# Deeper software pipelining of the first layer-norm phase: order of the Vector-engine steps and the wait before the power step

A Trainium2 kernel in raw Bass, reviewed for correctness before it was run.

## The reference

~~~python
import numpy as np
import jax
import jax.numpy as jnp
def _softmax(x, axis=-1):
    return jax.nn.softmax(x, axis=axis)
def _gelu(x):
    return jax.nn.gelu(x, approximate=True)
def _silu(x):
    return jax.nn.silu(x)
def _sigmoid(x):
    return jax.nn.sigmoid(x)
def _layernorm(x, axis=-1, eps=1e-05):
    m = jnp.mean(x, axis=axis, keepdims=True)
    v = jnp.var(x, axis=axis, keepdims=True)
    return (x - m) / jnp.sqrt(v + eps)
def _scatter_add(tgt, idx, src, axis=0):
    return tgt.at[idx].add(src)
def _segment_sum(src, seg, n):
    return jax.ops.segment_sum(src, seg, n)
kernel_name = 'mk_seq_preln_d1_jaxref_r8_15c86d'
def setup_inputs(seed: int=0):
    np.random.seed(seed)
    _w = jnp.asarray
    def _L0_attn_setup():
        import jax, jax.numpy as jnp
        import numpy as np
        DIM = 128
        DIM_INNER = 192
        BATCH = 4
        SEQ = 512
        def log_g(x):
            return jnp.where(x >= 0, jnp.log(jax.nn.relu(x) + 0.5), -jax.nn.softplus(-x))
        def associative_scan_log(log_coeffs, log_values):
            a_star = jnp.cumsum(log_coeffs, axis=1)
            log_h0_plus_b = jax.lax.cumlogsumexp(log_values - a_star, axis=1)
            return a_star + log_h0_plus_b
        def _reference_tuple_inner(x, W_hg, b_hg, W_out, b_out, h0):
            seq_len = x.shape[1]
            hg = jnp.einsum('bsd,ed->bse', x, W_hg) + b_hg
            hidden, gate = jnp.split(hg, 2, axis=-1)
            log_coeffs = -jax.nn.softplus(gate)
            log_z = -jax.nn.softplus(-gate)
            log_values = log_z + log_g(hidden)
            prev_log_hidden = jnp.broadcast_to(log_g(h0)[None, None, :], (x.shape[0], 1, h0.shape[0]))
            log_values = jnp.concatenate([prev_log_hidden, log_values], axis=1)
            log_coeffs = jnp.pad(log_coeffs, ((0, 0), (1, 0), (0, 0)))
            log_out = associative_scan_log(log_coeffs, log_values)
            out = jnp.exp(log_out[:, -seq_len:])
            next_hidden = out[:, -1:]
            next_log_hidden = log_out[:, -1:]
            y = jnp.einsum('bsd,ed->bse', out, W_out) + b_out
            return (y, next_hidden, next_log_hidden)
        key = jax.random.key(seed)
        ks = jax.random.split(key, 6)
        s_in = 1.0 / np.sqrt(DIM)
        s_out = 1.0 / np.sqrt(DIM_INNER)
        return {'x': jax.random.normal(ks[0], (BATCH, SEQ, DIM), jnp.float32), 'W_hg': jax.random.normal(ks[1], (2 * DIM_INNER, DIM), jnp.float32) * s_in, 'b_hg': jnp.zeros((2 * DIM_INNER,), jnp.float32), 'W_out': jax.random.normal(ks[2], (DIM, DIM_INNER), jnp.float32) * s_out, 'b_out': jnp.zeros((DIM,), jnp.float32), 'h0': jax.random.normal(ks[3], (DIM_INNER,), jnp.float32)}
    _L0_attn_in = _L0_attn_setup()
    def _L0_ffn_setup():
        import jax, jax.numpy as jnp
        import numpy as np
        B, S, D, H, E, F, K = (2, 128, 128, 16, 8, 512, 2)
        EPS = 1e-05
        def _layernorm(x, g, b):
            mu = jnp.mean(x, axis=-1, keepdims=True)
            var = jnp.mean(jnp.square(x - mu), axis=-1, keepdims=True)
            return (x - mu) * jax.lax.rsqrt(var + EPS) * g + b
        key = jax.random.key(seed)
        ks = jax.random.split(key, 12)
        w = lambda k, shape: jax.random.normal(k, shape, dtype=jnp.float32) * 0.02
        return {'x': jax.random.normal(ks[0], (B, S, D), dtype=jnp.float32), 'ln1_g': jnp.ones((D,), jnp.float32), 'ln1_b': jnp.zeros((D,), jnp.float32), 'ln2_g': jnp.ones((D,), jnp.float32), 'ln2_b': jnp.zeros((D,), jnp.float32), 'Wq': w(ks[1], (D, D)), 'Wk': w(ks[2], (D, D)), 'Wv': w(ks[3], (D, D)), 'Wo': w(ks[4], (D, D)), 'Wg': w(ks[5], (D, E)), 'W1': w(ks[6], (E, D, F)), 'b1': jnp.zeros((E, F), jnp.float32), 'W2': w(ks[7], (E, F, D)), 'b2': jnp.zeros((E, D), jnp.float32)}
    _L0_ffn_in = _L0_ffn_setup()
    _d = {'L0_attn_x': _L0_attn_in['x'], 'L0_attn_W_hg': _L0_attn_in['W_hg'], 'L0_attn_b_hg': _L0_attn_in['b_hg'], 'L0_attn_W_out': _L0_attn_in['W_out'], 'L0_attn_b_out': _L0_attn_in['b_out'], 'L0_attn_h0': _L0_attn_in['h0'], 'L0_ffn_ln1_g': _L0_ffn_in['ln1_g'], 'L0_ffn_ln1_b': _L0_ffn_in['ln1_b'], 'L0_ffn_ln2_g': _L0_ffn_in['ln2_g'], 'L0_ffn_ln2_b': _L0_ffn_in['ln2_b'], 'L0_ffn_Wq': _L0_ffn_in['Wq'], 'L0_ffn_Wk': _L0_ffn_in['Wk'], 'L0_ffn_Wv': _L0_ffn_in['Wv'], 'L0_ffn_Wo': _L0_ffn_in['Wo'], 'L0_ffn_Wg': _L0_ffn_in['Wg'], 'L0_ffn_W1': _L0_ffn_in['W1'], 'L0_ffn_b1': _L0_ffn_in['b1'], 'L0_ffn_W2': _L0_ffn_in['W2'], 'L0_ffn_b2': _L0_ffn_in['b2']}
    _x0 = _d['L0_attn_x']
    _d['L0_attn_x'] = jax.random.normal(jax.random.fold_in(jax.random.key(seed), 1), (32, 256, 128), dtype=_x0.dtype)
    del _x0
    return _d
def reference(L0_attn_x, L0_attn_W_hg, L0_attn_b_hg, L0_attn_W_out, L0_attn_b_out, L0_attn_h0, L0_ffn_ln1_g, L0_ffn_ln1_b, L0_ffn_ln2_g, L0_ffn_ln2_b, L0_ffn_Wq, L0_ffn_Wk, L0_ffn_Wv, L0_ffn_Wo, L0_ffn_Wg, L0_ffn_W1, L0_ffn_b1, L0_ffn_W2, L0_ffn_b2):
    def _L0_attn_ref(x, W_hg, b_hg, W_out, b_out, h0):
        import jax, jax.numpy as jnp
        import numpy as np
        DIM = 128
        DIM_INNER = 192
        BATCH = 4
        SEQ = 512
        def log_g(x):
            return jnp.where(x >= 0, jnp.log(jax.nn.relu(x) + 0.5), -jax.nn.softplus(-x))
        def associative_scan_log(log_coeffs, log_values):
            a_star = jnp.cumsum(log_coeffs, axis=1)
            log_h0_plus_b = jax.lax.cumlogsumexp(log_values - a_star, axis=1)
            return a_star + log_h0_plus_b
        def _reference_tuple_inner(x, W_hg, b_hg, W_out, b_out, h0):
            seq_len = x.shape[1]
            hg = jnp.einsum('bsd,ed->bse', x, W_hg) + b_hg
            hidden, gate = jnp.split(hg, 2, axis=-1)
            log_coeffs = -jax.nn.softplus(gate)
            log_z = -jax.nn.softplus(-gate)
            log_values = log_z + log_g(hidden)
            prev_log_hidden = jnp.broadcast_to(log_g(h0)[None, None, :], (x.shape[0], 1, h0.shape[0]))
            log_values = jnp.concatenate([prev_log_hidden, log_values], axis=1)
            log_coeffs = jnp.pad(log_coeffs, ((0, 0), (1, 0), (0, 0)))
            log_out = associative_scan_log(log_coeffs, log_values)
            out = jnp.exp(log_out[:, -seq_len:])
            next_hidden = out[:, -1:]
            next_log_hidden = log_out[:, -1:]
            y = jnp.einsum('bsd,ed->bse', out, W_out) + b_out
            return (y, next_hidden, next_log_hidden)
        return _reference_tuple_inner(x, W_hg, b_hg, W_out, b_out, h0)[0]
    def _L0_ffn_ref(x, ln1_g, ln1_b, ln2_g, ln2_b, Wq, Wk, Wv, Wo, Wg, W1, b1, W2, b2):
        import jax, jax.numpy as jnp
        import numpy as np
        B, S, D, H, E, F, K = (2, 128, 128, 16, 8, 512, 2)
        EPS = 1e-05
        def _layernorm(x, g, b):
            mu = jnp.mean(x, axis=-1, keepdims=True)
            var = jnp.mean(jnp.square(x - mu), axis=-1, keepdims=True)
            return (x - mu) * jax.lax.rsqrt(var + EPS) * g + b
        Bb, Ss, Dd = x.shape
        Dh = Dd // H
        h = _layernorm(x, ln1_g, ln1_b)
        q = (h @ Wq).reshape(Bb, Ss, H, Dh)
        k = (h @ Wk).reshape(Bb, Ss, H, Dh)
        v = (h @ Wv).reshape(Bb, Ss, H, Dh)
        scores = jnp.einsum('bqhd,bkhd->bhqk', q, k) / jnp.sqrt(jnp.float32(Dh))
        attn = jax.nn.softmax(scores, axis=-1)
        ctx = jnp.einsum('bhqk,bkhd->bqhd', attn, v).reshape(Bb, Ss, Dd)
        x = x + ctx @ Wo
        m = _layernorm(x, ln2_g, ln2_b)
        xt = m.reshape(-1, Dd)
        T = xt.shape[0]
        probs = jax.nn.softmax(xt @ Wg, axis=-1)
        wts, idx = jax.lax.top_k(probs, K)
        wts = wts / jnp.sum(wts, axis=-1, keepdims=True)
        h1 = jax.nn.gelu(jnp.einsum('td,edf->etf', xt, W1) + b1[:, None, :])
        ye = jnp.einsum('etf,efd->etd', h1, W2) + b2[:, None, :]
        sel = ye[idx, jnp.arange(T)[:, None], :]
        moe_out = jnp.sum(wts[..., None] * sel, axis=1).reshape(Bb, Ss, Dd)
        return x + moe_out
    x = L0_attn_x
    x = x + _L0_attn_ref(_layernorm(x, axis=-1), L0_attn_W_hg, L0_attn_b_hg, L0_attn_W_out, L0_attn_b_out, L0_attn_h0)
    x = x + _L0_ffn_ref(_layernorm(x, axis=-1), L0_ffn_ln1_g, L0_ffn_ln1_b, L0_ffn_ln2_g, L0_ffn_ln2_b, L0_ffn_Wq, L0_ffn_Wk, L0_ffn_Wv, L0_ffn_Wo, L0_ffn_Wg, L0_ffn_W1, L0_ffn_b1, L0_ffn_W2, L0_ffn_b2)
    return x
_drawn_inputs = setup_inputs
def setup_inputs(seed=0):
    import zlib
    import numpy as np
    out = dict(_drawn_inputs(seed))
    spreads = {'L0_attn_b_hg': (0.0, 0.1),
     'L0_attn_b_out': (0.0, 0.1),
     'L0_ffn_ln1_g': (1.0, 0.6),
     'L0_ffn_ln1_b': (0.0, 0.8),
     'L0_ffn_ln2_g': (1.0, 0.6),
     'L0_ffn_ln2_b': (0.0, 0.8),
     'L0_ffn_b1': (0.0, 0.8),
     'L0_ffn_b2': (0.0, 0.28)}
    factors = {'L0_attn_h0': 3.165,
     'L0_ffn_Wq': 8.0,
     'L0_ffn_Wk': 8.0,
     'L0_ffn_Wv': 3.4,
     'L0_ffn_Wo': 3.972,
     'L0_ffn_W1': 3.478,
     'L0_ffn_W2': 3.185}
    for name, (base, spread) in spreads.items():
        noise = np.random.default_rng([zlib.crc32(name.encode()), seed]).standard_normal(out[name].shape)
        drawn = base * np.exp(spread * noise) if base else spread * noise
        out[name] = jnp.asarray(drawn.astype(out[name].dtype))
    for name, factor in factors.items():
        out[name] = (out[name] * factor).astype(out[name].dtype)
    return out
~~~

## The kernel before

This version passed the check below.

Parts that the change does not touch are left out, as marked.

~~~python
from contextlib import ExitStack
import numpy as np
import concourse.bass as bass
from concourse import mybir
ALU = mybir.AluOpType
ACT = mybir.ActivationFunctionType
AX = mybir.AxisListType
F32 = mybir.dt.float32
F16 = mybir.dt.float16
I32 = mybir.dt.int32
U32 = mybir.dt.uint32
P = 128
D = 128
NB, SL = 32, 256
T = NB * SL
NT = T // P
NG = NT // 4
NO = NT // 8
DI = 192
HC = DI // 2
HK = 64
NCH = DI // HK
H, DH = 16, 8
NE, F = 8, 512
FC = F // P
BS = 256
# ... lines 27 to 33 left out
NBLK = BLK0[-1]
HN, HBLK = TILE0[1], BLK0[1]
EPS = 1e-5
MUL = 32.0
BIG = 3.0e38
C_ID = 0
C_TRI = C_ID + P
C_KEY = C_TRI + P
C_END = C_KEY + NE
# ... lines 43 to 51 left out
def layer_kernel(nc, x, w_hg, b_hg, w_out, b_out, h0, g1, be1, g2, be2, wq, wk, wv, wo, wg, w1, b1,
# ... lines 53 to 55 left out
    xs = nc.dram_tensor("expert_in", (NBLK * BS, 2 * D), F16, kind="Internal").ap()
    ys = nc.dram_tensor("expert_out", (NBLK * BS, D), F32, kind="Internal").ap()
    hl_dram = nc.dram_tensor("qk_parts", (NB, P, 4, SL), F16, kind="Internal").ap()
    ctx = ExitStack()
    with ctx:
        def sb(name, shape, dt=F32):
            return ctx.enter_context(nc.sbuf_tensor(name, shape, dt))
        def sem(name):
            return ctx.enter_context(nc.semaphore(name))
        bank = [ctx.enter_context(nc.psum_tensor(f"bank{k}", [P, 512], F32)) for k in range(8)]
# ... lines 66 to 69 left out
        X = sb("X", [P, NT, D])
        HT = sb("HT", [P, T])
        HTS = HT[:, :].bitcast(F16).rearrange("p (c t) -> p c t", c=2)
        MH = HT[:, :].rearrange("p (n d) -> p n d", d=D)
        V32 = MH
        MHL = HT[:, :].bitcast(F16).rearrange("p (n d) -> p n d", d=2 * D)
        Z = sb("Z", [P, NT, D])
# ... lines 77 to 102 left out
        QK = [sb(f"QK{s}", [P, 4, 2, SL], F16) for s in range(4)]
        VA = [sb(f"VA{s}", [P, 16, 64]) for s in range(2)]
# ... lines 105 to 125 left out
        PT = [view(512) for _ in range(8)]
        CT = view(512).rearrange("p (a t) -> p a t", a=2)
# ... lines 128 to 130 left out
        CN = view(2 * D).rearrange("p (t d) -> p t d", t=2)
        CNT = view(SL)
        at[0] = 0
        MT = [view(2 * 512) for _ in range(2)]
# ... lines 135 to 146 left out
        XT = [view(2 * BS, F16).rearrange("p (c t) -> p c t", c=2) for _ in range(4)]
        G32 = [view(FC * BS) for _ in range(2)]
        GH = [view(FC * BS, F16) for _ in range(2)]
        GL = [view(FC * BS, F16) for _ in range(2)]
        YB = [view(2 * D).rearrange("p (h d) -> p h d", h=2) for _ in range(2)]
# ... lines 152 to 160 left out
        more_in = sem("more_in")
        x_in = [sem(f"x_in{k}") for k in range(NO)]
        dve_own = sem("dve_own")
        pool_own = sem("pool_own")
# ... lines 165 to 178 left out
        nmr1 = sem("nmr1")
        xh1a = sem("xh1a")
        xh1p = sem("xh1p")
        tp1 = sem("tp1")
        xt_hi = sem("xt_hi")
        xt_lo = sem("xt_lo")
# ... lines 185 to 264 left out
        NPAR = 24
        LEAD = 26
# ... lines 267 to 288 left out
            return not isinstance(b, int) or 0 <= b < NBLK
        block = ctx.enter_context(nc.Block())
        @block.sync
        def _(sp):
            def load_x(j):
                sp.dma_start(octet(X, j), x_tok[:, 8 * j:8 * j + 8, :]).then_inc(x_in[j], 16)
            def par(dst, src):
                sp.dma_start(dst, src, allow_slow_non_contiguous=True).then_inc(params_in, 16)
            def per_channel(h, col, src):
                for c, lo, hi, u, at_ in ((0, 0, 64, 0, 0), (1, 64, 96, 0, 0), (1, 0, 32, 1, 32), (2, 32, 96, 1, 0)):
                    par(col[64 * h + at_:64 * h + at_ + hi - lo, :, c:c + 1], src[lo:hi, u::2])
            def more(dst, src):
                sp.dma_start(dst, src).then_inc(more_in, 16)
            load_x(0)
            sp.dma_start(cst[:, :], const).then_inc(const_in, 16)
            load_x(1)
            sp.dma_start(whg_in, w_hg).then_inc(hg_in, 16)
            load_x(2)
            load_x(3)
            for k, src in enumerate((wq, wk, wv)):
                sp.dma_start(w3_in[:, k, :], src).then_inc(qkv_in, 16)
            load_x(4)
            load_x(5)
            sp.wait_ge(preset, 2)
            for r in range(4):
                sp.dma_start(bo32[32 * r:32 * r + 1, :], b_out).then_inc(bout_in, 16)
            load_x(6)
            load_x(7)
            for h in range(2):
                par(wout[64 * h:64 * h + 64, :, :], w_out.rearrange("(c r) d -> r c d", r=HK))
                per_channel(h, bhg, b_hg)
                per_channel(h, h0s[:, :].rearrange("p (a c) -> p a c", a=1), h0)
            for k, src in enumerate((g1, be1, g2, be2)):
                par(aff[:, k:k + 1], src)
            par(wos[:, :], wo)
            par(wgs[:, :], wg)
            more(blkn[:, :], const_blk)
            more(b1s[:, :], b1)
            more(b2s[:, :, :], b2.rearrange("(a e) d -> a e d", a=1).broadcast_to([P, NE, D]))
            sp.wait_ge(x_in[NO - 1], 16)
            sp.wait_ge(zero_ready, 1)
            rows = NBLK * BS // P
            xz = xs.rearrange("(p r) d -> p (r d)", r=rows)
            for k in range(rows * D // 512):
                sp.dma_start(xz[:, 1024 * k:1024 * k + 1024], zero.bitcast(F16)).then_inc(rows_clear, 16)
            sp.wait_ge(qk_zero, 4)
            for s in range(4):
                sp.dma_start(QK[s][31::32, :, :, :].rearrange("j g c t -> j (g c t)"), const_sel).then_inc(edge_in, 16)
            for i in range(NG):
                sp.wait_ge(hi_ready, i + 1)
                sp.wait_ge(lo_ready, i + 1)
                sp.dma_start(hl_dram[2 * i:2 * i + 2].rearrange("b p c t -> p b (c t)"),
                             hl[i % 2].rearrange("p b c t -> p b (c t)")).then_inc(hl_out[i % 2], 16)
            def load_qk(n):
                k = n // 2
                sp.wait_ge(hl_out[k % 2], 16 * (k // 2 + 1))
                if n >= 4:
                    sp.wait_ge(st_done, 16 * (n - 4) + 16)
                else:
                    sp.wait_ge(edge_in, 64)
                for r, (q, k) in enumerate(((0, 2), (1, 2), (0, 3))):
                    sp.dma_start(QK[n % 4][r::4, :, :, :], hl_dram[n, :, q:k + 1:k - q, :]
                                 .rearrange("(m g) c t -> m g c t", g=4)).then_inc(qk_in[n % 4], 16)
            def load_max(n):
                sp.wait_ge(nmt_ready, n + 1)
                sp.dma_start(QK[n % 4][31::32, :, 0, :], nmt[n % 2])\
                  .then_inc(nmt_in[n % 4], 16)
            for n in range(3):
                load_qk(n)
            def load_weight(k):
                if k >= 2:
                    sp.wait_ge(wsplit, 2 * (k - 1))
                e = k % NE
                if k < NE:
                    sp.dma_start(wst[k % 2][:, :], w1[e]).then_inc(wst_in[k % 2], 16)
                else:
                    sp.dma_start(wst[k % 2][:, :].rearrange("p (c f) -> p c f", c=FC),
                                 w2[e].rearrange("(c f) d -> f c d", f=P)).then_inc(wst_in[k % 2], 16)
            load_max(0)
            for n in range(1, NB):
                if n + 2 < NB:
                    load_qk(n + 2)
                load_max(n)
                if n < 2 * NE:
                    load_weight(n - 1)
                if n == 2 * NE - 1:
                    load_weight(n)
            def store_block(b, s):
                sp.wait_ge(yb_ready, b + 1)
                sp.dma_start(ys[bass.ds(b * BS, BS), :].rearrange("(h p) d -> p h d", p=P), YB[s])\
                  .then_inc(yb_out[s], 16)
            def load_block(b, q):
                sp.dma_start_transpose(XT[q], xs[bass.ds(b * BS, BS), :]).then_inc(xt_in[q], 16)
            def blocks_io(b, q):
                if exists(b + 4):
                    sp.wait_ge(up_done, b + 1)
                    load_block(b + 4, q)
                store_block(b, q % 2)
            sp.wait_ge(tab_ready, 2)
            sp.wait_ge(scattered[0], 32 * HN)
            for q in range(4):
                load_block(q, q)
            blocks(sp, 0, blocks_io, second_part=lambda: sp.wait_ge(scattered[1], 32 * (NT - HN)))
            for i in range(NG):
                sp.wait_ge(comb, i + 1)
                sp.dma_start(out_tok[:, 4 * i:4 * i + 4, :], ob[i % 2]).then_inc(o_out[i % 2], 16)
            for s in range(2):
                sp.wait_ge(o_out[s], 16 * NG // 2)
        @block.gpsimd
        def _(pool):
            nc.gpsimd.memset(mhalf[:, :, :], -0.5).then_inc(preset, 1)
            def power(j, ready, done, n):
                pool.wait_ge(ready, j + 1)
                nc.gpsimd.tensor_tensor(rr[j % 2][:, 0:n, :], vv[j % 2][:, 0:n, :], mhalf[:, 0:n, :], ALU.pow)\
                    .then_inc(done, 1)
            def scaled(dst, src, j, n, t):
                return nc.gpsimd.tensor_scalar(dst, src, rr[j % 2][:, n, t:t + 1], nmr[j % 2][:, n, t:t + 1],
                                               ALU.mult, ALU.add)
            def power1(j):
                if j >= 2:
                    pool.wait_ge(tp1, j - 1)
                power(j, norm1, rs1, 1)
            def normed1(j):
                pool.wait_ge(nmr1, j + 1)
                if j >= 2:
                    pool.wait_ge(tp1, j - 1)
                for t in range(4, 8):
                    last = scaled(xh[j % 2][:, t, :], X[:, 8 * j + t, :], j, 0, t)
                last.then_inc(xh1p, 1)
            nc.gpsimd.memset(bo32, 0.0).then_inc(preset, 1)
            nc.gpsimd.memset(zero, 0.0).then_inc(zero_ready, 1)
            nc.gpsimd.memset(bo16[:, :, :], 0.0).then_inc(preset, 1)
            nc.gpsimd.memset(ones16[:, :], 1.0).then_inc(preset, 1)
            for s in range(2):
                nc.gpsimd.memset(VA[s][:, :, :], 0.0).then_inc(pool_own, 1)
            nc.gpsimd.memset(ones[:, :], 1.0).then_inc(ones_ready, 1)
            for s in range(2):
                nc.gpsimd.memset(QK[s][:, :, :, :].rearrange("p g c t -> p (g c t)"), 0.0).then_inc(qk_zero, 1)
            pool.wait_ge(pool_own, 2)
            for s in range(2):
                for gg in range(2):
                    nc.gpsimd.memset(VA[s][:, :, 48 * gg + DH:48 * gg + DH + 1], 1.0).then_inc(preset, 1)
            pool.wait_ge(preset, 8)
            power1(0)
            for j in range(NO):
                if j + 1 < NO:
                    power1(j + 1)
                normed1(j)
                if j == 2:
                    pool.wait_ge(hg_in, 16)
                    nc.gpsimd.tensor_copy(whg[:, 0, :], whg_in).then_inc(whg_ready, 1)
                if j == 3:
                    pool.wait_ge(whg_ready, 1)
                    nc.gpsimd.tensor_tensor(whg[:, 1, :], whg_in, whg[:, 0, :], ALU.subtract).then_inc(whg_ready, 1)
                if j == 4:
                    pool.wait_ge(bout_in, 64)
                    nc.gpsimd.tensor_copy(bo_hi, bo32).then_inc(pool_own, 1)
                    pool.wait_ge(pool_own, 3)
                    for h in range(2):
                        nc.gpsimd.tensor_copy(bo16[64 * h:64 * h + 1, 0, :], bo_hi[64 * h:64 * h + 1, :])\
                            .then_inc(bout_ready, 1)
                        pool.wait_ge(bout_ready, 2 * h + 1)
                        nc.gpsimd.tensor_tensor(bo16[64 * h + 32:64 * h + 33, 0, :], bo32[64 * h + 32:64 * h + 33, :],
                                                bo_hi[64 * h + 32:64 * h + 33, :], ALU.subtract).then_inc(bout_ready, 1)
                        pool.wait_ge(bout_ready, 2 * h + 2)
                if j == 5:
                    pool.wait_ge(qkv_in, 48)
                    for a in range(2):
                        for gp in range(2):
                            nc.gpsimd.tensor_copy(
                                w3[:, a, :].rearrange("p (j d g) -> p g j d", d=DH, g=4)[:, 2 * gp:2 * gp + 2, :, :],
                                w3_in[:, a, 64 * gp:64 * gp + 64].rearrange("p (j g d) -> p g j d", g=2, d=DH))\
                                .then_inc(w3_perm, 1)
                    nc.gpsimd.tensor_copy(w3[:, 2, :], w3_in[:, 2, :]).then_inc(w3_perm, 1)
            nc.gpsimd.tensor_copy(id16[:, :], ident).then_inc(id_ready, 1)
            pool.wait_ge(b3_done, 1)
            nc.gpsimd.tensor_scalar(w3[:, :, :], w3[:, :, :], aff[:, 0:1], 1.0, ALU.mult, ALU.mult)\
                .then_inc(pool_own, 1)
            pool.wait_ge(pool_own, 4)
            nc.gpsimd.tensor_copy(w3h[:, :, :], w3[:, :, :]).then_inc(w3_ready, 1)
            pool.wait_ge(w3_ready, 1)
            nc.gpsimd.tensor_tensor(w3l[:, :, :], w3[:, :, :], w3h[:, :, :], ALU.subtract).then_inc(w3_ready, 1)
            def power3(j):
                if j >= 2:
                    pool.wait_ge(z_act, 2 * j - 2)
                power(j, norm3, rs3, 2)
            def normed3(i):
                j = i // 2
                pool.wait_ge(nmr3, j + 1)
                if i >= 4:
                    pool.wait_ge(tp3, i - 3)
                for t in range(4):
                    k = 4 * (i % 2) + t
                    last = scaled(xh[j % 2][:, k, :], X[:, 4 * i + t, :], j, 1, k)
                last.then_inc(xh3, 1)
                k = 4 * (i % 2) + 3
                scaled(Z[:, 4 * i + 3, :], X[:, 4 * i + 3, :], j, 0, k).then_inc(z_pool, 1)
            power3(0)
            for j in range(NO):
                normed3(2 * j)
                normed3(2 * j + 1)
                if j + 1 < NO:
                    power3(j + 1)
            def expand(b):
                pool.wait_ge(v3_ready, b // 2 + 1)
                if b >= 2:
                    pool.wait_ge(pv_done, 4 * (b - 2) + 4)
                src = V32[:, 2 * b:2 * b + 2, :].rearrange("p k (h e d) -> p (k h) e d", e=2, d=DH)
                dst = VA[b % 2][:, :, :].rearrange("p a c -> p (a c)")
                for gg in range(2):
                    last = nc.gpsimd.tensor_copy(
                        VA[b % 2][:, :, 48 * gg:48 * gg + DH], src[:, :, gg, :])
                    last.then_inc(va_ready, 1)
            def split_weight(k):
                whi, wlo = (w1h, w1l) if k < NE else (w2h, w2l)
                e, src = k % NE, wst[k % 2][:, :]
                pool.wait_ge(wst_in[k % 2], 16 * (k // 2 + 1))
                if k < NE:
                    pool.wait_ge(b1_done, k + 1)
                    nc.gpsimd.tensor_scalar(src, src, aff[:, 2:3], 1.0, ALU.mult, ALU.mult).then_inc(w1_own, 1)
                    pool.wait_ge(w1_own, k + 1)
                nc.gpsimd.tensor_copy(whi[:, e, :], src).then_inc(wsplit, 1)
                pool.wait_ge(wsplit, 2 * k + 1)
                nc.gpsimd.tensor_tensor(wlo[:, e, :], src, whi[:, e, :], ALU.subtract).then_inc(wsplit, 1)
            pool.wait_ge(rows_clear, 16 * (NBLK * BS // 512))
            expand(0)
            expand(1)
            for b in range(2, SEQ0[1]):
                expand(b)
                split_weight(b - 2)
            for k in range(SEQ0[1] - 2, 2 * NE):
                split_weight(k)
            def power5(j):
                if j >= 2:
                    pool.wait_ge(xh5a, j - 1)
                power(j, norm5, rs5, 1)
            def lo5(j):
                pool.wait_ge(hi5_ready, j + 1)
                nc.gpsimd.tensor_tensor(octet(MHL, j)[:, :, D:2 * D], xh[j % 2][:, :, :], octet(MHL, j)[:, :, 0:D],
                                        ALU.subtract).then_inc(mh_ready, 1)
            def norm5_step(j, first):
# ... lines 530 to 544 left out
            for b in range(SEQ0[1], NB):
                if b >= SEQ0[1] + 2:
                    expand(b)
                for q in range(4):
                    pool.wait_ge(st_done, 16 * b + 4 * q + 1)
                    scatter(2 * (b - SEQ0[1]) + q // 2, q % 2)
            for j in range(OCT0[1], NO):
                norm5_step(j, OCT0[1])
            lo5(NO - 1)
            pool.wait_ge(mh_ready, NO)
            pool.wait_ge(idx_ready, 2)
            for n in range(HN, NT):
                for k in range(2):
# ... lines 558 to 560 left out
                    scatter(n, k)
            pool.wait_ge(base_ready, NO)
            pool.wait_ge(scattered[0], 32 * HN)
            pool.wait_ge(scattered[1], 32 * (NT - HN))
# ... lines 565 to 576 left out
        def _(act):
            def copy(dst, src):
                return nc.scalar.activation(dst, src, ACT.Copy)
            def normed1(j):
                act.wait_ge(nmr1, j + 1)
                if j >= 2:
                    act.wait_ge(tp1, j - 1)
                for t in range(4):
                    last = nc.scalar.activation(xh[j % 2][:, t, :], X[:, 8 * j + t, :], ACT.Identity,
                                                bias=nmr[j % 2][:, 0, t:t + 1], scale=rr[j % 2][:, 0, t:t + 1])
                last.then_inc(xh1a, 1)
            def hi1(j):
                act.wait_ge(tp1, j + 1)
                for h in range(2):
                    last = copy(HTS[:, 0, 1024 * j + 512 * h:1024 * j + 512 * h + 512], bank[4 + 2 * (j % 2) + h][:, :])
                last.then_inc(xt_hi, 1)
            act.wait_ge(zero_ready, 1)
            for s in range(2, 4):
# ... lines 595 to 597 left out
                last.then_inc(qk_zero, 1)
            for j in range(NO):
                normed1(j)
                if j >= 1:
                    hi1(j - 1)
            hi1(NO - 1)
            act.wait_ge(b3_done, 1)
            copy(bqkv[:, :], bank[3][:, 0:3]).then_inc(b3_ready, 1)
            act.wait_ge(bias_ready, 1)
            nc.scalar.activation(h0g[:, :], h0s[:, :], ACT.Sigmoid).then_inc(h0_sig, 1)
            def gates(u):
                s, c, k = u % 3, u % NCH, u % 2
                H_, G_ = bank[2 * k][:, :], bank[2 * k + 1][:, :]
# ... lines 611 to 616 left out
                nc.scalar.activation(ag[s], G_, ACT.Sigmoid, bias=bh2[:, 1, c:c + 1], scale=-1.0).then_inc(sig_g, 1)
            for u in range(NCH * NO):
                gates(u)
            def zed(i):
# ... lines 621 to 656 left out
            def max_evac(n):
                act.wait_ge(nmt_done, n + 1)
                if n >= 2:
                    act.wait_ge(nmt_in[(n - 2) % 4], 16 * ((n - 2) // 4 + 1))
                nc.scalar.activation(nmt[n % 2], bank[7][0:H, 0:SL], ACT.Copy, scale=1.0 / MUL)\
                    .then_inc(nmt_ready, 1)
            def ctx_evac(b):
                act.wait_ge(pv_done, 4 * b + 4)
                if b:
                    act.wait_ge(ctt_done, b)
                copy(CT, bank[4 + b % 2][:, :].rearrange("p (a t) -> p a t", a=2)).then_inc(ct_ready, 1)
            def cnt_evac(b):
                act.wait_ge(cnt_done, b + 1)
                nc.scalar.activation(CNT, bank[6][:, 0:SL], ACT.Identity, bias=bqkv[:, 2:3]).then_inc(cnt_ready, 1)
            def attention(first, last):
                max_evac(first)
                for b in range(first, last + 1):
                    for c in range(16):
                        if b < last:
                            exp_step(16 * b + c)
                        if b > first and c == 3:
                            ctx_evac(b - 1)
                        if b + 1 < last and c == 8:
                            max_evac(b + 1)
                        if b > first and c == 10:
                            cnt_evac(b - 1)
            def normed5(j):
                act.wait_ge(nmr5, j + 1)
                if j >= 2:
                    act.wait_ge(tp5, j - 1)
                for t in range(4):
                    last = nc.scalar.activation(xh[j % 2][:, t, :], Z[:, 8 * j + t, :], ACT.Identity,
                                                bias=nmr[j % 2][:, 0, t:t + 1], scale=rr[j % 2][:, 0, t:t + 1])
                last.then_inc(xh5a, 1)
            def evac5(j):
                act.wait_ge(tp5, j + 1)
                if j >= 2:
                    act.wait_ge(lg_done, j - 1)
                for h in range(2):
                    last = nc.scalar.activation(MT[j % 2][:, 512 * h:512 * h + 512], bank[4 + 2 * (j % 2) + h][:, :],
                                                ACT.Identity, bias=aff[:, 3:4], scale=aff[:, 2:3])
                last.then_inc(mt_ready, 1)
            def rows5(j):
                act.wait_ge(xh5a, j + 1)
                act.wait_ge(xh5d, j + 1)
                copy(octet(MHL, j)[:, :, 0:D], xh[j % 2][:, :, :]).then_inc(hi5_ready, 1)
            for part in range(2):
                if part:
                    act.wait_ge(route_done, 1)
                attention(SEQ0[part], SEQ0[part + 1])
                for j in range(OCT0[part], OCT0[part + 1]):
                    normed5(j)
                    if j > OCT0[part]:
                        evac5(j - 1)
                    rows5(j)
                evac5(OCT0[part + 1] - 1)
                act.wait_ge(dif_ready, part + 1)
                n = TILE0[part + 1] - TILE0[part]
                nc.scalar.activation(w_2[:, 0:n], dif[:, 0:n], ACT.Exp).then_inc(exp6, 1)
            act.wait_ge(tab_ready, 2)
            def gelu(b, s):
                e = act.value_load(blke[0:1, bass.ds(b, 1)], min_val=0, max_val=NE - 1)
                act.wait_ge(up_done, b + 1)
                used(act, gl_ready, b - 1)
                for c in range(FC):
                    last = nc.scalar.activation(G32[s][:, BS * c:BS * c + BS],
                                                bank[2 + 2 * s + c // 2][:, BS * (c % 2):BS * (c % 2) + BS],
                                                ACT.Gelu_apprx_tanh, bias=b1s[:, bass.ds(e * FC + c, 1)])
                last.then_inc(gelu_done, 1)
            def experts(b, q):
                if exists(b + 2):
                    gelu(b + 2, q % 2)
            blocks(act, -2, experts)
        @block.vector
        def _(dve):
            V = nc.vector
            count = [0]
            def own(ins):
                ins.then_inc(dve_own, 1)
                count[0] += 1
            def settled():
                dve.wait_ge(dve_own, count[0])
            def stats(j, buf):
                for t in range(8):
                    last = V.bn_stats(mom[:, t, :], buf[:, 8 * j + t, :])
                own(last)
                settled()
            def moments(j, done, second=False):
                s = j % 2
                V.tensor_tensor(ssum[:, :], mom[:, :, 1], mom[:, :, 4], ALU.add)
                V.tensor_tensor(sdif[:, :], mom[:, :, 1], mom[:, :, 4], ALU.subtract)
                own(V.tensor_tensor(sm2[:, :], mom[:, :, 2], mom[:, :, 5], ALU.add))
                settled()
                V.tensor_scalar(mean[s][:, :], ssum[:, :], 0.5, None, ALU.mult)
                own(V.scalar_tensor_tensor(sq[:, :], sdif[:, :], D / 4.0, sdif[:, :], ALU.mult, ALU.mult))
                settled()
                own(V.tensor_tensor(sq[:, :], sm2[:, :], sq[:, :], ALU.add))
                settled()
                if second:
                    V.tensor_scalar(vv[s][:, 1, :], sq[:, :], (1.0 + EPS) / D, EPS * EPS, ALU.mult, ALU.add)
                V.tensor_scalar(vv[s][:, 0, :], sq[:, :], 1.0 / D, EPS, ALU.mult, ALU.add).then_inc(done, 1)
            def offsets(j, rs, done, n=1):
                s = j % 2
                dve.wait_ge(rs, j + 1)
                for r in range(n):
                    last = V.scalar_tensor_tensor(nmr[s][:, r, :], mean[s][:, :], -1.0, rr[s][:, r, :],
                                                  ALU.mult, ALU.mult)
                last.then_inc(done, 1)
            def moments1(j):
                dve.wait_ge(x_in[j], 16)
                stats(j, X)
                moments(j, norm1)
            def lo1(j):
                dve.wait_ge(xt_hi, j + 1)
                for h in range(2):
                    t = slice(1024 * j + 512 * h, 1024 * j + 512 * h + 512)
                    last = V.scalar_tensor_tensor(HTS[:, 1, t], HTS[:, 0, t], -1.0, bank[4 + 2 * (j % 2) + h][:, :],
                                                  ALU.mult, ALU.add)
                last.then_inc(xt_lo, 1)
            moments1(0)
            for j in range(NO):
                if j + 1 < NO:
                    moments1(j + 1)
                offsets(j, rs1, nmr1)
                if j >= 1:
                    lo1(j - 1)
                if j == NO - 1:
                    dve.wait_ge(params_in, 16 * NPAR)
                    V.tensor_scalar(bh2[:, 0, :], bhg[:, 0, :], 0.5, None, ALU.add)
                    V.tensor_scalar(bh2[:, 1, :], bhg[:, 1, :], -1.0, None, ALU.mult).then_inc(bias_ready, 1)
            lo1(NO - 1)
            dve.wait_ge(h0_sig, 1)
            dve.wait_ge(bias_ready, 1)
            own(V.scalar_tensor_tensor(h0g[:, :], h0s[:, :], 0.5, h0g[:, :], ALU.add, ALU.max))
            settled()
            def values(u):
                s, c = u % 3, u % NCH
                dve.wait_ge(sig_h, u + 1)
                V.scalar_tensor_tensor(gv[s], bank[2 * (u % 2)][:, :], bh2[:, 0, c:c + 1], sh[s], ALU.add, ALU.max)\
                    .then_inc(g_ready, 1)
            def product(u):
                s = u % 3
                dve.wait_ge(g_ready, u + 1)
                dve.wait_ge(sig_g, u + 1)
                V.tensor_tensor(zg[s], zg[s], gv[s], ALU.mult).then_inc(v_ready, 1)
            def scans(u):
                s, c, j = u % 3, u % NCH, u // NCH
                dve.wait_ge(v_ready, u + 1)
                if c == 0 and j >= 2:
                    dve.wait_ge(y_done, j - 1)
                for b in range(2):
                    t = slice(SL * b, SL * b + SL)
                    V.tensor_tensor_scan(ot[j % 2][:, c, t], ag[s][:, t], zg[s][:, t], h0g[:, c:c + 1],
                                         ALU.mult, ALU.add).then_inc(scan_done, 1)
            def add_y(j):
                dve.wait_ge(y_done, j + 1)
                for h in range(2):
                    x = tiles(X, 2 * j + h)
                    V.tensor_tensor(x, bank[4 + 2 * (j % 2) + h][:, :].rearrange("p (n d) -> p n d", d=D),
                                    x, ALU.add).then_inc(x1_ready, 1)
            values(0)
            for u in range(NCH * NO):
                product(u)
                if u + 1 < NCH * NO:
                    values(u + 1)
                scans(u)
                if u % NCH == 2 and u > NCH:
                    add_y(u // NCH - 1)
            add_y(NO - 1)
            def lo3(i):
                dve.wait_ge(ht_hi, i + 1)
                V.scalar_tensor_tensor(htg[i % 2][:, 1, :], htg[i % 2][:, 0, :], -1.0, bank[6 + i % 2][:, :],
                                       ALU.mult, ALU.add).then_inc(ht_lo, 1)
            def parts3(i):
                s = i % 2
                dve.wait_ge(hi_ready, i + 1)
                for c in range(2):
                    last = V.scalar_tensor_tensor(hl[s][:, :, 2 * c + 1, :],
                                                  bank[3 * s + c][:, :].rearrange("p (b t) -> p b t", b=2),
                                                  bqkv[:, c:c + 1], hl[s][:, :, 2 * c, :], ALU.add, ALU.subtract)
                last.then_inc(lo_ready, 1)
            def moments3(j):
                dve.wait_ge(x1_ready, 2 * j + 2)
                stats(j, X)
                moments(j, norm3, True)
            moments3(0)
            for j in range(NO):
                if j >= 2:
                    dve.wait_ge(z_pool, 2 * j - 2)
                offsets(j, rs3, nmr3, 2)
                if j >= 1:
                    lo3(2 * j - 1)
                if j + 1 < NO:
                    moments3(j + 1)
                if j >= 1:
                    parts3(2 * j - 2)
                lo3(2 * j)
                if j >= 1:
                    parts3(2 * j - 1)
            lo3(NG - 1)
            parts3(NG - 2)
            parts3(NG - 1)
            def max_chunk(u):
                n, g, j = u // 16, u // 4 % 4, u % 4
                dve.wait_ge(s_done, u + 1)
                if u % 16 == 0 and n >= 2:
                    dve.wait_ge(nmt_done, n - 1)
                V.tensor_reduce(nmax[n % 2][:, :, 4 * j + g],
                                bank[u % 2][:, :].rearrange("p (q t) -> p q t", q=2),
                                AX.X, ALU.max, negate=True).then_inc(max_done, 1)
            def b1_add(k):
                dve.wait_ge(b1_done, k + 1)
                dve.wait_ge(more_in, 48)
                V.tensor_tensor(b1s[:, FC * k:FC * k + FC], b1s[:, FC * k:FC * k + FC],
                                bank[7][:, 256 + FC * k:256 + FC * k + FC], ALU.add).then_inc(b1_added, 1)
            def ctx_norm(b):
                dve.wait_ge(ctt_done, b + 1)
                src = bank[6][:, :].rearrange("p (t h r) -> p t h r", t=2, r=16)
                V.reciprocal(rden, src[:, :, :, DH]).then_inc(den_ready, 1)
                dve.wait_ge(den_ready, b + 1)
                if b:
                    dve.wait_ge(cnt_done, b)
                V.tensor_tensor(CN.rearrange("p t (h d) -> p t h d", d=DH), src[:, :, :, 0:DH],
                                rden[:, :, :, None].broadcast_to([P, 2, H, DH]), ALU.mult).then_inc(cn_ready, 1)
            def ctx_add(b):
                dve.wait_ge(wo_done, b + 1)
                z2 = Z[:, 2 * b:2 * b + 2, :]
                V.tensor_tensor(z2, bank[7][:, 0:2 * D].rearrange("p (n d) -> p n d", d=D), z2, ALU.add)\
                    .then_inc(x3_ready, 1)
            def attention(first, last):
                for u in range(16 * first, 16 * first + LEAD):
                    max_chunk(u)
                for b in range(first, last + 1):
                    for c in range(16):
                        if 16 * b + c + LEAD < 16 * last:
                            max_chunk(16 * b + c + LEAD)
                        if c == 4 and 2 <= b < 2 + NE:
                            b1_add(b - 2)
                        if b > first and c == 6:
                            ctx_norm(b - 1)
                        if b > first and c == 13:
                            ctx_add(b - 1)
            def moments5(j):
                dve.wait_ge(x3_ready, 4 * j + 4)
                stats(j, Z)
                moments(j, norm5)
            def normed5(j):
                s = j % 2
                offsets(j, rs5, nmr5)
                if j >= 2:
                    dve.wait_ge(tp5, j - 1)
# ... lines 908 to 996 left out
            y_out(NBLK - 1, 1)
            dve.wait_ge(base_ready, NO)
            for i in range(NG):
                if i < GRP0[1]:
# ... lines 1001 to 1018 left out
        def _(pe):
# ... lines 1020 to 1025 left out
            pe.wait_ge(const_in, 16)
            for j in range(NO):
                pe.wait_ge(xh1a, j + 1)
                if j >= 2:
                    pe.wait_ge(xt_lo, j - 1)
                transposes(bank[4 + 2 * (j % 2)], xh[j % 2], 0)
                pe.wait_ge(xh1p, j + 1)
                transposes(bank[5 + 2 * (j % 2)], xh[j % 2], 4).then_inc(tp1, 1)
            pe.wait_ge(w3_perm, 5)
            pe.wait_ge(params_in, 16 * NPAR)
# ... lines 1036 to 1058 left out
            def y_step(j):
# ... lines 1060 to 1072 left out
                last.then_inc(y_done, 1)
            for u in range(NCH * NO):
                hidden_gate(u)
                if u % NCH == 1 and u > NCH:
                    y_step(u // NCH - 1)
            y_step(NO - 1)
            def tp3_step(i):
                pe.wait_ge(xh3, i + 1)
# ... lines 1081 to 1280 left out
def kernel(**inputs):
# ... lines 1282 to 1311 left out
    args = [nc.dram_tensor(k, v.shape, mybir.dt.from_np(v.dtype), kind="ExternalInput").ap()
            for k, v in arrays.items()]
    args.append(nc.dram_tensor("out", (NB, SL, D), F32, kind="ExternalOutput").ap())
# ... lines 1315 to 1317 left out
~~~

## The change

The first normalisation works octet by octet across four engines. The Vector engine computes moments, offsets and low halves, GpSimd takes the power and normalises half the tiles, ScalarE normalises the other half and TensorE transposes. The change runs the moments two octets ahead and delays the low-half step by one octet, so the Vector engine waits less on the transpose chain. The power step now waits only until ScalarE has finished with the `rr` slot, rather than for the transposes that follow. The bias preparation moves one trip earlier.

~~~diff
--- before.py
+++ after.py
@@ -405,9 +405,9 @@
                 return nc.gpsimd.tensor_scalar(dst, src, rr[j % 2][:, n, t:t + 1], nmr[j % 2][:, n, t:t + 1],
                                                ALU.mult, ALU.add)
             def power1(j):
                 if j >= 2:
-                    pool.wait_ge(tp1, j - 1)
+                    pool.wait_ge(xh1a, j - 1)
                 power(j, norm1, rs1, 1)
             def normed1(j):
                 pool.wait_ge(nmr1, j + 1)
                 if j >= 2:
@@ -773,18 +773,20 @@
                     last = V.scalar_tensor_tensor(HTS[:, 1, t], HTS[:, 0, t], -1.0, bank[4 + 2 * (j % 2) + h][:, :],
                                                   ALU.mult, ALU.add)
                 last.then_inc(xt_lo, 1)
             moments1(0)
+            moments1(1)
             for j in range(NO):
-                if j + 1 < NO:
-                    moments1(j + 1)
                 offsets(j, rs1, nmr1)
-                if j >= 1:
-                    lo1(j - 1)
-                if j == NO - 1:
+                if j >= 2:
+                    lo1(j - 2)
+                if j + 2 < NO:
+                    moments1(j + 2)
+                if j == NO - 2:
                     dve.wait_ge(params_in, 16 * NPAR)
                     V.tensor_scalar(bh2[:, 0, :], bhg[:, 0, :], 0.5, None, ALU.add)
                     V.tensor_scalar(bh2[:, 1, :], bhg[:, 1, :], -1.0, None, ALU.mult).then_inc(bias_ready, 1)
+            lo1(NO - 2)
             lo1(NO - 1)
             dve.wait_ge(h0_sig, 1)
             dve.wait_ge(bias_ready, 1)
             own(V.scalar_tensor_tensor(h0g[:, :], h0s[:, :], 0.5, h0g[:, :], ALU.add, ALU.max))
~~~

## The check

The check is the build for the chip, then a run in the instruction-level simulator with its race detector on. The run must end, and the outputs must be finite and agree with the reference within bounds. The ways it can end:

A. it passes
B. a data race: two accesses to the same memory (SBUF, PSUM or DRAM) that nothing orders, a PSUM bank conflict among them
C. a semaphore race: a wait that different increments can meet, or an increment or clear that is not ordered with a wait and can change what the wait sees
D. deadlock or hang: instructions wait on each other for ever, whether the build finds the cycle, the simulator stops, or the run times out
E. NaN or inf turns up in an output or on the way
F. wrong values: finite, but they differ from the reference by more than the check allows
G. a read of memory that was never written or still holds another tile's data, or an access out of bounds
H. the build refuses the kernel: no space, an operand or instruction that the hardware rules do not allow, or a check of the builder such as low-precision accumulation
I. the chip stops the program with an error

## The review, before the run

NO = 8, and `rr`, `nmr`, `vv`, `mean` and `xh` have two slots (`j % 2`).

**`rr[j%2]` (least trusted).** `power1(j)` on Pool overwrites it. The readers of octet j-2 are the Vector engine's `offsets(j-2)`, ScalarE `normed1(j-2)` and Pool `normed1(j-2)`.
- ScalarE is covered by `pool.wait_ge(xh1a, j - 1)`. `xh1a` reaches j-1 exactly when `normed1(j-2)` ends.
- The old `tp1` wait also implied `xh1p >= j-1`, so Pool's own reads were known to be complete. The new wait does not imply that.
- Pool order is now `power1(j-1)`, `normed1(j-2)`, `power1(j)`. The `tensor_scalar` reading `rr[0][:, 0, 7:8]` can sit directly before the `pow` writing `rr[0]`.
- `norm1 >= j+1` does not help. It follows `lo1(j-4)`, which proves Pool only up to octet j-4.
- What remains is a same-engine write after read in program order. Each Q7 core handles the same 16 partitions in both instructions and takes them in order. The Trainium skill's GPSIMD page warns only of reads of partitions that another core wrote, which does not occur here.
- The kernel's explicit self-waits (`settled()`, `pool_own`) visibly guard reads or writes after writes. A detector that demands completion for a same-engine write after read would flag this place.

**`nmr[j%2]`.** `offsets(j)` waits `rs1 >= j+1`, which is `power1(j)` complete.
- That follows `xh1a >= j-1` for ScalarE.
- It also follows Pool's `normed1(j-2)`, by in-order completion. The kernel already relies on that order in `last.then_inc(xh1p, 1)`. Safe.

**`vv[j%2]`, `mean[j%2]`.** `moments1(j+2)` now comes after `offsets(j)`.
- That step waited for `power1(j)`, the reader of `vv`.
- It is itself the reader of `mean`, and several `settled()` calls precede the new write. Safe.

**`mom`, `ssum`, `sdif`, `sm2`, `sq`.** The opening pair `moments1(0)`, `moments1(1)` runs in the same order as before. Each reuse is separated by `settled()`, and `count` follows the new program order. Safe.

**`xh[j%2]`.** Both `normed1` writers keep `wait_ge(tp1, j - 1)`. Safe.

**Banks 4 to 7.** ScalarE `hi1` reads first, and `lo1` waits `xt_hi >= j+1`. PE trip j waits `xt_lo >= j-1`, which is `lo1(j-2)`. No two engines share a bank at once. Later users come after `lo1(7)`, because the scans that feed `y_step` follow it on the Vector engine.

**Deadlock.** Trip j of the Vector engine needs `power1(j)`, which needs `xh1a >= j-1` and `norm1 >= j+1`.
- `moments1(j)` ran in trip j-2, and `normed1(j-2)` needs `offsets(j-2)` and `tp1 >= j-3`.
- `lo1(j-2)` needs `hi1(j-2)`, which comes after ScalarE `normed1(j-1)` and needs `tp1 >= j-1`.
- PE trip j-2 needs `xt_lo >= j-3`, which is `lo1(j-4)` from trip j-2.
- Pool `normed1(j-2)` sits behind `power1(j-1)`, whose moments ran in trip j-3.
- Every dependence points backwards. At j = 2, `power1(2)` needs `xh1a >= 1` and `norm1 >= 3`, and both are reached.

**Counts.** `moments1` runs for 0, 1, then 2 to 7, giving `norm1` = 8. `lo1` runs for 0 to 5, then 6 and 7, giving `xt_lo` = 8. `xh1a` is raised only by ScalarE, one per octet, so the added waiter creates no ambiguous wait.

**Bias step.** At j = 6 it waits for 16·24 on `params_in`. Per half: one `wout`, four `bhg` and four `h0s` transfers. 2·9 + 4 + 2 = 24. SP issues these after `load_x(7)`, blocked only by `preset >= 2`, which Pool's first memsets meet. `bias_ready` still rises once.

**Numerics, shapes, build.** No operand or formula changes.

Chances: A 70%, B 22%, C 1%, D 3%, E 1%, F 1%, G 1%, H 1%, I 0%.
Forecast: A

## The result

The version failed with a data race.

~~~text
RaceCondition: Single-core race (core 0)
WRITE(rr0) without proper synchronization with prior op READ(rr0) which is Pool instruction #22, but this WRITE is only synchronized with Pool instructions through #20.
Prior Instruction I-724 :  PL TensorScalarPtr wait:S[nmr1]>=1 out=[dt.float32@xh0_set+512:[[1024, 128], [1, 128]]] in=[dt.float32@X_set+512:[[8192, 128], [1, 128]], dt.float32@rr0_set+4:[[16, 128], [1, 1]], dt.float32@nmr0_set+4:[[16, 128], [1, 1]]] op0=AluOpType.mult reverse0=False op1=AluOpType.add reverse1=False apply_transpose=False is_tensor_scalar_addr=False is_scalar_tensor_tensor=False is_tensor_tensor_scan=False negate_second_output=False 
Current Instruction I-730 :  PL TensorTensor wait:S[norm1]>=3 out=[dt.float32@rr0_set:[[16, 128], [1, 8]]] in=[dt.float32@vv0_set:[[16, 128], [1, 8]], dt.float32@mhalf_set:[[16, 128], [1, 8]]] op=AluOpType.pow  update:S[rs1]++1
~~~

## The repair

A later version passed the same check. Against the failing version:

~~~diff
--- before.py
+++ after.py
@@ -401,18 +401,19 @@
                 pool.wait_ge(ready, j + 1)
                 nc.gpsimd.tensor_tensor(rr[j % 2][:, 0:n, :], vv[j % 2][:, 0:n, :], mhalf[:, 0:n, :], ALU.pow)\
                     .then_inc(done, 1)
             def scaled(dst, src, j, n, t):
                 return nc.gpsimd.tensor_scalar(dst, src, rr[j % 2][:, n, t:t + 1], nmr[j % 2][:, n, t:t + 1],
                                                ALU.mult, ALU.add)
             def power1(j):
                 if j >= 2:
                     pool.wait_ge(xh1a, j - 1)
+                    pool.wait_ge(xh1p, j - 1)
                 power(j, norm1, rs1, 1)
             def normed1(j):
                 pool.wait_ge(nmr1, j + 1)
                 if j >= 2:
                     pool.wait_ge(tp1, j - 1)
                 for t in range(4, 8):
                     last = scaled(xh[j % 2][:, t, :], X[:, 8 * j + t, :], j, 0, t)
                 last.then_inc(xh1p, 1)
             nc.gpsimd.memset(bo32, 0.0).then_inc(preset, 1)
~~~

## Why

The fault is in `power1(j)`, where `pool.wait_ge(tp1, j - 1)` became `pool.wait_ge(xh1a, j - 1)`. The slot `rr[j % 2]` that `power` overwrites has readers on three engines in octet j-2. The Vector engine's `offsets` reads it for all eight tiles, ScalarE's `normed1` reads it for tiles 0 to 3, and Pool's own `normed1` reads it through `scaled` for tiles 4 to 7. `xh1a` is raised only by ScalarE, after its wait on `nmr1` from `offsets`, so the new wait speaks for the ScalarE and Vector reads and not for Pool's.

The old wait covered Pool's reads as well. PE raises `tp1` only after `pe.wait_ge(xh1a, j + 1)` and `pe.wait_ge(xh1p, j + 1)`, and `xh1p` sits on the last of Pool's four `tensor_scalar` instructions.

**The trips in the message**
- The current instruction is the `pow` into `rr0` with `wait:S[norm1]>=3`. `power` waits for `j + 1`, so this is `power1(2)`.
- The prior instruction writes `xh0_set+512` from `X_set+512` under `nmr1>=1`. A tile is 128 elements wide, so this is octet 0, t = 4: the first of Pool's four in `normed1(0)`.
- It reads `rr0_set+4`, one element per partition. The `pow` writes elements 0 to 7 of the same rows, so the two overlap at element 4.

**Why the order stops at #20**
- Pool's code order is `power1(0)`, `power1(1)`, `normed1(0)`, `power1(2)`.
- `power1(2)` waits for `xh1a >= 1`. That follows ScalarE `normed1(0)`, which waits for `nmr1 >= 1` from `offsets(0)`, which waits for `rs1 >= 1`, raised by `power1(0)`.
- `norm1 >= 3` comes from `moments1(2)`, which the new Vector order places after `offsets(0)`. That chain also reaches back to `power1(0)` and no further.
- If `power1(0)` is #20, `power1(1)` is #21 and the t = 4 instruction is #22, as printed. The gap of two fits; the absolute numbers were not counted out.

So no semaphore that the `pow` waited on says that #22 had completed. The detector does not count Pool's program order as order between this read and this write.

**The repair**
- The one added line is `pool.wait_ge(xh1p, j - 1)`. At j = 2 it asks for 1, raised when t = 7 of `normed1(0)` completes, and t = 4 comes before that on the same engine.
- The repaired version passed, so the detector accepts that increment for the three earlier instructions too.
- The line gives a real completion edge between the read and the rewrite; it does not merely hide the pair from the check. It cannot deadlock, because `normed1(j-2)` stands ahead of `power1(j)` in Pool's own stream.
- `pool.wait_ge(xh1a, j - 1)` must stay for ScalarE's reads.

The Vector-engine reordering of `moments1`, `offsets`, `lo1` and the bias step is not the cause. It is unchanged in the version that passed.

**Not settled**
- Whether putting the `tp1` wait back beside the new Vector order would also pass: not run.
- What the extra wait costs in time: not run.

## On a chip

Harm on a chip looks unlikely: the Trainium skill's GPSIMD reference says that each Q7 core serves the same 16 partitions of every instruction and starts the next one after finishing its own share, and here the read and the write cover the same rows of `rr0` on the same partitions. The page gives stale data only for partitions that another core wrote. No chip run is shown, so this rests on that page and the operands in the message alone.

## The review in hindsight

The review went to the right buffer, named the `pow` and one of Pool's four reads before it (t = 7, where the message names t = 4), and saw that the new wait does not imply `xh1p`. It even wrote that a detector demanding completion "would flag this place", then gave B 22% and forecast A.

The sentence "What remains is a same-engine write after read in program order" is true; the step that went wrong is the weight put on it. The argument that follows it answers whether the chip would read wrong data, while the check asks whether a semaphore orders the pair. That the detector accepts program order was taken as the likelier case without support.

The remark that self-waits such as `settled()` guard "reads or writes after writes" was too narrow. In `moments`, `mean` is computed from `ssum`. The `own` and `settled()` pairs that follow also put that read before the next octet's write of `ssum`. The old `tp1` wait did the same for Pool's reads of `rr`. Removing the only completion edge without a replacement was visible in the diff, and walking `xh1a >= 1` back to `rs1 >= 1` would have shown that it reaches only `power1(0)`.

The findings on deadlock and counts stand, since the repaired version keeps that order and passed.

## What to carry to other kernels

When a wait on a late stage is replaced by one on an earlier stage, list every reader of the buffer about to be rewritten, those on the writing engine included, and find for each a completion semaphore or, for those on the writing engine, an explicit drain. In this check, program order on GpSimd did not order a read before a later write, even where the chip's documentation suggests that it does no harm. Walk each wait that the writing engine has passed, the new one included, back through its increments: the last instruction of the writing engine that any of these chains reaches is as far as this check took that engine's own reads to be ordered.
